# A change to a kernel

A Trainium2 kernel in raw Bass. Each change is traced through the code before it is run; then its result is given, and at the end why.

## The inputs

From the reference program:

~~~python
kernel_name = 'mk_decoder_preln_d1_seqx_r2_da12f2'
~~~

The reference program's inputs, by name, type and shape:

~~~text
x: float32 [8, 224, 512]
ctx_768: float32 [8, 750, 384]
L0_attn_w_qkv: float32 [2048, 512]
L0_attn_w_gated: float32 [1024, 512]
L0_attn_w_proj: float32 [512, 1024]
L0_attn_decay: float32 [8]
L0_xattn_Wq: float32 [512, 512]
L0_xattn_Wk: float32 [384, 512]
L0_xattn_Wv: float32 [384, 512]
L0_xattn_Wo: float32 [512, 512]
L0_xattn_bo: float32 [512]
L0_ffn_w1: float32 [2048, 512]
L0_ffn_b1: float32 [2048]
L0_ffn_w2: float32 [512, 2048]
L0_ffn_b2: float32 [512]
L0_ffn_gamma: float32 [512]
L0_ffn_beta: float32 [512]
~~~

## The kernel

This version passes the check below. Parts that the changes do not touch are left out, as marked.

~~~python
from contextlib import ExitStack
import numpy as np
import concourse.bass as bass
from concourse import mybir
F32 = mybir.dt.float32
F32R = mybir.dt.float32r
BF16 = mybir.dt.bfloat16
ALU = mybir.AluOpType
ACT = mybir.ActivationFunctionType
AX = mybir.AxisListType
NB, T, D = 8, 224, 512
TT = 112
H = 8
DK, DV = 64, 128
SC, DC = 750, 384
ST = 125
NST = SC // ST
KC = D // 128
CC = DC // 128
HID = 2048
HC = HID // 128
NTOK = NB * T
FT = NTOK // 128
EPS = 1e-5
MAGIC = 12582912.0
QK_SCALE = DK ** -0.5
NBIT = 8
SWAP = [i ^ 1 for i in range(32)]
def raw(ap):
    return ap.bitcast(F32)
def wait(eng, sem, value):
    if not isinstance(value, int) or value > 0:
        eng.wait_ge(sem, value)
def mm3(pe, out, l_hi, l_lo, r_hi, r_lo, start=True, stop=True):
    pe.matmul(out, l_hi, r_hi, start=start, stop=False)
    pe.matmul(out, l_hi, r_lo, start=False, stop=False)
    return pe.matmul(out, l_lo, r_hi, start=False, stop=stop)
def build(nc, x, ctx_t, wa, wp, wb, w1, w2, decay, bo, b1, b2, gamma, beta, ident, xpos, bits, out):
    g_scr = nc.dram_tensor("g_scr", (NB, 128, H, T), F32, kind="Internal").ap()
    pw_scr = nc.dram_tensor("pw_scr", (H, T + TT), F32, kind="Internal").ap()
    x1_scr = nc.dram_tensor("x1_scr", (NB, T, D), F32, kind="Internal").ap()
    x2_scr = nc.dram_tensor("x2_scr", (NB, T, D), F32, kind="Internal").ap()
# ... lines 43 to 45 left out
    with stack:
        def alloc(into, name, shape, dt):
            return into.enter_context(nc.sbuf_tensor(name, shape, dt))
        def sem(name):
            return stack.enter_context(nc.semaphore(name))
        P = stack.enter_context(nc.psum_tensor("psum", [128, 8, 512], F32))
        def bank_bf(k):
            return P[:, k, :].bitcast(BF16)
# ... lines 54 to 129 left out
        k_lo = alloc(pb, "k_lo", [128, KC, SC], F32R)
        v_cat = alloc(pb, "v_cat", [ST, NST, 4, 4, DK], F32R)
        ctx_raw = alloc(pb, "ctx_raw", [128, CC, SC], F32)
        o_f = alloc(pb, "o_f", [128, KC, T], F32)
# ... lines 134 to 148 left out
        prob = alloc(pb, "prob", [TT, 2, 2, SC], F32)
        pt_hi = alloc(pb, "pt_hi", [ST, 3, 2 * T], F32R)
        pt_lo = alloc(pb, "pt_lo", [ST, 3, 2 * T], F32R)
        pb.close()
        ph = ExitStack()
# ... lines 154 to 258 left out
        bv_hi_done = sem("bv_hi_done")
        bv_lo_done = sem("bv_lo_done")
        sc_full = sem("sc_full")
        max_done = sem("max_done")
        exp_done = sem("exp_done")
        pt_full = sem("pt_full")
        pt_hi_done = sem("pt_hi_done")
        pt_lo_done = sem("pt_lo_done")
        o_full = sem("o_full")
        o_tmp_done = sem("o_tmp_done")
        o_sum = sem("o_sum")
        r_inv = sem("r_inv")
        r_exp = sem("r_exp")
# ... lines 272 to 302 left out
        RING = (6, 7, 4, 5)
        A_LN0 = 1
        CONSTS = 16 * (3 + NBIT)
        D_STEPS = NBIT + 2
# ... lines 307 to 325 left out
            def load_x(b):
                sp.wait_ge(xn_done, 2 * b)
                sp.wait_ge(xt_full, 2 * b)
                sp.dma_start(xb[:, :, :], x[b].rearrange("(t p) d -> p t d", p=TT)).then_inc(x_in, 16)
            def store_g(b):
                sp.wait_ge(g_done, G0 + 4 * b + 4)
                sp.dma_start(g_scr[b], g_f[:, :, :]).then_inc(g_out, 16)
# ... lines 333 to 336 left out
        def a_pool():
# ... lines 338 to 343 left out
            pool.tensor_tensor(pw_bit, pw_dec, pw_exp, ALU.pow).then_inc(d_pow, 1)
            def ln(b):
                pool.wait_ge(ln_var, 2 * b + 2)
                pool.sem_inc(held_pool, 1)
                pool.tensor_scalar(ln_ve, ln_mv[:, :, 1], EPS, None, ALU.add).then_inc(ln_eps, 1)
                pool.wait_ge(ln_eps, b + 1)
                pool.tensor_tensor(ln_rs, ln_ve, mhalf[:TT, 0:2], ALU.pow).then_inc(ln_rstd, 1)
            def rot(b):
                for u in range(4):
                    pool.wait_ge(qk_raw_done, 4 * b + u + 1)
                    if u >= 2:
                        pool.wait_ge(qk_rot, 4 * b + u - 1)
                    table = tab[:, 2 * (u // 2), 2 * (u % 2):2 * (u % 2) + 2, :].rearrange("p c t -> p (c t)")
                    pool.tensor_tensor(qk_cos[:, u % 2, :], qk_raw[:, u % 2, :], table, ALU.mult).then_inc(qk_cos_done, 1)
            def gn(b):
                for t in range(2):
                    pool.wait_ge(gn_var, 16 * b + 8 * t + 8)
                    pool.sem_inc(held_pool, 1)
                    pool.tensor_scalar(gn_ve[:, t, :], gn_mv[:, t, :, 1], EPS, None, ALU.add).then_inc(gn_eps, 1)
                    pool.wait_ge(gn_eps, 2 * b + t + 1)
                    pool.tensor_tensor(gn_rs[:, t, :], gn_ve[:, t, :], mhalf[:TT, 0:H], ALU.pow).then_inc(gn_rstd, 1)
            ln(0)
            with pool.Fori(0, NB - 1) as b:
                rot(b)
                ln(b + 1)
                gn(b)
            rot(NB - 1)
# ... lines 371 to 383 left out
                def qk_copy(u):
                    act.wait_ge(qk_full, 4 * b + u + 1)
                    if u >= 2:
                        act.wait_ge(qk_shuf, 4 * b + u - 1)
                        act.wait_ge(qk_cos_done, 4 * b + u - 1)
                    act.activation(qk_raw[:, u % 2, :], P[:, RING[u], 0:2 * T], ACT.Copy).then_inc(qk_raw_done, 1)
                def qk_split(u):
                    act.wait_ge(qk_rot, 4 * b + u + 1)
                    act.activation(qk_hi[:, u // 2, 2 * (u % 2):2 * (u % 2) + 2, :].rearrange("p c t -> p (c t)"),
                                   qk_sin[:, u % 2, :], ACT.Copy).then_inc(qk_hi_done, 1)
                def v_split(u):
                    act.wait_ge(v_full, 4 * b + u + 1)
                    act.activation(v_hi[:, u // 2, (u % 2) * 512:(u % 2 + 1) * 512], P[:TT, RING[u], :], ACT.Copy).then_inc(v_hi_done, 1)
# ... lines 397 to 423 left out
        def a_dve():
            dve = nc.vector
            dve.sem_inc(g_done, G0)
            def ln(b):
                dve.wait_ge(x_in, 16 * b + 16)
                for t in range(2):
                    dve.bn_stats(ln_st[:, t, :], xb[:, t, :]).then_inc(ln_stats, 1)
                for t in range(2):
                    dve.wait_ge(ln_stats, 2 * b + t + 1)
                    dve.sem_inc(held_dve, 1)
                    dve.bn_aggr(ln_mv[:, t, :], ln_st[:, t, :]).then_inc(ln_var, 1)
                dve.wait_ge(ln_rstd, b + 1)
                for t in range(2):
                    dve.tensor_scalar(xb[:, t, :], xb[:, t, :], ln_mv[:, t, 0:1], ln_rs[:, t:t + 1], ALU.subtract, ALU.mult).then_inc(xn_done, 1)
            ln(0)
            for n in range(6):
                dve.wait_ge(wa_split_hi, n + 1)
# ... lines 441 to 453 left out
            dve.wait_ge(d_mat, 1)
            def body(b, prefetch):
                for t in range(2):
                    dve.wait_ge(xt_hi_done, 2 * b + t + 1)
# ... lines 458 to 481 left out
                for u in range(4):
                    dve.wait_ge(v_hi_done, 4 * b + u + 1)
                    half = slice((u % 2) * 512, (u % 2 + 1) * 512)
                    dve.tensor_tensor(v_lo[:, u // 2, half], P[:TT, RING[u], :], raw(v_hi[:, u // 2, half]), ALU.subtract).then_inc(v_lo_done, 1)
                if prefetch:
                    ln(b + 1)
                for h in range(H + 1):
                    if h < H:
# ... lines 490 to 561 left out
                def outputs(h):
                    pe.wait_ge(s_lo_done, 8 * b + h + 1)
                    if h == 0:
                        pe.wait_ge(nrm_done, A_LN0 + 2 * b)
                    cols, v = slice((h % 4) * DV, (h % 4 + 1) * DV), slice(h * DV, (h + 1) * DV)
                    mm3(pe, P[:TT, h // 4, cols], s_hi[:, h % 2, 0:TT], s_lo[:, h % 2, 0:TT], v_hi[:, 0, v], v_lo[:, 0, v])
                    mm3(pe, P[:TT, 2 + h // 4, cols], s_hi[:, h % 2, TT:T], s_lo[:, h % 2, TT:T], v_hi[:, 0, v], v_lo[:, 0, v], True, False)
                    mm3(pe, P[:TT, 2 + h // 4, cols], s_hi[:, h % 2, T:T + TT], s_lo[:, h % 2, T:T + TT], v_hi[:, 1, v], v_lo[:, 1, v],
                        False, True).then_inc(pv_done, 1)
# ... lines 571 to 592 left out
        WP_LOADS, WB_LOADS = 2, 4
        W_CUTS = [(0, 4), (4, 7), (7, 10), (10, 14)]
        F_PIECES = [(k, c) for k in range(2) for c in range(4)]
        W_USES = WP_LOADS + WB_LOADS + 2 * len(F_PIECES)
        def w_source(n):
            if n < WP_LOADS:
                return wp[n * 512:(n + 1) * 512, :].rearrange("(c p) n -> p c n", p=128), 4, 512
            if n < WP_LOADS + WB_LOADS:
                a, b = W_CUTS[n - WP_LOADS]
                return wb[a * 128:b * 128, :].rearrange("(c p) n -> p c n", p=128), b - a, 512
            k, c = F_PIECES[(n - WP_LOADS - WB_LOADS) % len(F_PIECES)]
            if k == 0:
                return w1[c * 128:(c + 1) * 128, :].rearrange("(c p) n -> p c n", p=128), 1, HID
            return w2[c * 512:(c + 1) * 512, :].rearrange("(c p) n -> p c n", p=128), 4, 512
        def w_place(n):
            _, chunks, width = w_source(n)
            return w_raw[:, n % 2, 0:chunks * width].rearrange("p (c n) -> p c n", c=chunks)
        def w_target(hi, n):
            if n < WP_LOADS:
                return (wp_hi if hi else wp_lo)[:, 4 * n:4 * n + 4, :]
            a, b = W_CUTS[n - WP_LOADS]
            return (wb_hi if hi else wb_lo)[:, a:b, :]
        N_SPLIT = WP_LOADS + WB_LOADS
# ... lines 616 to 625 left out
            def pair(j, last):
                for k in range(2):
                    sp.wait_ge(x1_done, X10 + 4 * j + 2 * k + 2)
                    sp.dma_start(x1_scr[2 * j + k].rearrange("(t p) d -> p t d", p=TT), xo[:, :, :]).then_inc(x1_out, 16)
                    if not last or k == 0:
                        sp.dma_start(xr[:, :, :], x[2 * j + k + 1].rearrange("(t p) d -> p t d", p=TT)).then_inc(xr_in, 16)
                    if not last:
                        sp.wait_ge(gs_lo, 2 * j + k + 1)
                        sp.dma_start(g_in[:, k, :, :], g_scr[2 * j + k + 2]).then_inc(g_back[k], 16)
# ... lines 635 to 637 left out
        def a2_pool():
            pool = nc.gpsimd
            pool.wait_ge(t_full, 4 * NB)
            pool.wait_ge(g_out, 16 * NB + 16)
            pool.memset(ones[:, :], 1.0).then_inc(ones_done, 1)
            for n in range(WP_LOADS, W_USES):
                pool.wait_ge(w_used[n % 2], n // 2)
                pool.dma_start(w_place(n), w_source(n)[0]).then_inc(w_in[n % 2], 16)
        def w_arrived(eng, n):
            if n < WP_LOADS:
                eng.wait_ge(wp_in[n], 16)
            else:
                eng.wait_ge(w_in[n % 2], 16 * (n // 2))
        def a2_act():
            act = nc.scalar
            def w_hi_part(n):
                w_arrived(act, n)
                act.activation(w_target(True, n), w_place(n), ACT.Copy).then_inc(w_hi_done, 1)
            def w_abs(m):
                n = N_SPLIT + m
                w_arrived(act, n)
                if m >= 1:
                    act.wait_ge(wf_abs, m)
                act.activation(w_t1[:, :], w_raw[:, n % 2, :], ACT.Abs, accum_out=w_sum[:, m:m + 1]).then_inc(wf_abs, 1)
                act.wait_ge(wf_abs, m + 1)
                act.sem_inc(w_used[n % 2], 1)
            for n in range(WP_LOADS):
                w_hi_part(n)
            for b in range(NB):
                act.wait_ge(g_back[b % 2], 16 * (b // 2 + 1))
                if b >= 2:
                    act.wait_ge(y_full, 2 * b - 2)
                act.activation(g_hi[:, b % 2, :, :], g_in[:, b % 2, :, :], ACT.Copy).then_inc(gs_hi, 1)
                if b < 4:
                    w_hi_part(WP_LOADS + b)
                elif b < 6:
                    for m in range(4 * (b - 4), 4 * (b - 4) + 4):
                        w_abs(m)
        def a2_dve():
            dve = nc.vector
            dve.sem_inc(x1_done, X10)
            def w_lo_part(n):
                dve.wait_ge(w_hi_done, n + 1)
                dve.tensor_tensor(w_target(False, n), w_place(n), raw(w_target(True, n)), ALU.subtract).then_inc(w_used[n % 2], 1)
            def f_quant(m):
                n = N_SPLIT + len(F_PIECES) + m
                k, c = F_PIECES[m]
                w_arrived(dve, n)
                if m >= 1:
                    dve.wait_ge(wf_q, 3 * m)
                dve.tensor_scalar(w_t1[:, :], w_raw[:, n % 2, :], wq_inv[:, k:k + 1], -1.0, ALU.mult, ALU.max).then_inc(wf_q, 1)
                dve.wait_ge(wf_q, 3 * m + 1)
                dve.sem_inc(w_used[n % 2], 1)
                dve.tensor_scalar(w_t1[:, :], w_t1[:, :], 1.0, MAGIC, ALU.min, ALU.add).then_inc(wf_q, 1)
                dve.wait_ge(wf_q, 3 * m + 2)
                dst = w1_q[:, c, :] if k == 0 else w2_q[:, 4 * c:4 * c + 4, :].rearrange("p c n -> p (c n)")
                dve.tensor_scalar(dst, w_t1[:, :], MAGIC, None, ALU.subtract).then_inc(wf_q, 1)
            def f_scale():
                dve.wait_ge(wf_abs, 8)
                dve.tensor_reduce(w_tot[:, :], w_sum[:, 0:8].rearrange("p (k c) -> p k c", k=2), AX.X, ALU.add).then_inc(wf_sum, 1)
                dve.wait_ge(wf_tot, 1)
                dve.tensor_scalar(w_mean[:, :], P[:, 4, 0:2], 1.0 / (D * HID), EPS, ALU.mult, ALU.max).then_inc(wf_scale, 1)
                dve.wait_ge(wf_scale, 1)
                dve.reciprocal(wq_inv[:, :], w_mean[:, :]).then_inc(wf_scale, 1)
                dve.wait_ge(wf_scale, 2)
            for n in range(WP_LOADS):
                w_lo_part(n)
            for b in range(NB):
                dve.wait_ge(gs_hi, b + 1)
                dve.tensor_tensor(g_lo[:, b % 2, :, :], g_in[:, b % 2, :, :], raw(g_hi[:, b % 2, :, :]), ALU.subtract).then_inc(gs_lo, 1)
                if b >= 1:
                    residual_a2(b - 1)
                if b < 4:
                    w_lo_part(WP_LOADS + b)
                if b == 6:
                    f_scale()
                if b >= 6:
                    for m in range(4 * (b - 6), 4 * (b - 6) + 4):
                        f_quant(m)
            residual_a2(NB - 1)
        def residual_a2(b):
            dve = nc.vector
            dve.wait_ge(xr_in, 16 * b + 16)
            if b >= 1:
                dve.wait_ge(x1_out, 16 * b)
            for t in range(2):
                dve.wait_ge(y_full, 2 * b + t + 1)
                dve.tensor_tensor(xo[:, t, :], P[:TT, 2 * (b % 2) + t, :], xr[:, t, :], ALU.add).then_inc(x1_done, 1)
        def a2_pe():
            pe = nc.tensor
            pe.wait_ge(w_used[0], 1)
            pe.wait_ge(w_used[1], 1)
            def pair(j):
                for k in range(2):
                    pe.wait_ge(gs_lo, 2 * j + k + 1)
                    for t in range(2):
                        pe.wait_ge(x1_done, 4 * j + 2 * k + t + 1)
                        tile = slice(t * TT, (t + 1) * TT)
                        for c in range(H):
                            m = mm3(pe, P[:TT, 2 * k + t, :], g_hi[:, k, c, tile], g_lo[:, k, c, tile], wp_hi[:, c, :], wp_lo[:, c, :],
                                    c == 0, c == H - 1)
                        m.then_inc(y_full, 1)
            with pe.Fori(0, NB // 2 - 1) as j:
                pair(j)
            pe.wait_ge(wf_sum, 1)
            pe.wait_ge(ones_done, 1)
            pe.matmul(P[:, 4, 0:2], ones[:, :], w_tot[:, :], start=True, stop=True).then_inc(wf_tot, 1)
            pair(NB // 2 - 1)
        X20 = 2
        NT = 3 * H
        K_WIDE = (376, 374)
        K_HALF = (slice(0, 376), slice(376, SC))
        KV_BANK = (6, 7, 4, 5)
        on_hi, on_lo = k_hi[:, :, 0:T], k_lo[:, :, 0:T]
        def score_row(t):
            return P[:TT, 2 * t:2 * t + 2, :].rearrange("p b n -> p (b n)")[:, 0:SC]
        def b_sync():
            sp = nc.sync
            sp.wait_ge(y_full, 2 * NB)
            sp.wait_ge(wf_q, 24)
            sp.wait_ge(x1_out, 16 * NB)
            sp.dma_start(bo_b[:, :], bo.rearrange("(a n) -> a n", a=1).broadcast_to([TT, D])).then_inc(bo_in, 16)
            sp.dma_start(xc[:, :, :], x1_scr[0].rearrange("(t p) d -> p t d", p=TT)).then_inc(b_x_in, 16)
            sp.dma_start(ctx_raw[:, :, :], ctx_t[0].rearrange("(c p) s -> p c s", p=128)).then_inc(c_in, 16)
            with sp.Fori(0, NB - 1) as b:
                sp.wait_ge(c_lo_done, 3 * b + 3)
                sp.dma_start(ctx_raw[:, :, :], ctx_t[b + 1].rearrange("(c p) s -> p c s", p=128)).then_inc(c_in, 16)
                sp.wait_ge(b_xbias, 2 * b + 2)
                sp.dma_start(xc[:, :, :], x1_scr[b + 1].rearrange("(t p) d -> p t d", p=TT)).then_inc(b_x_in, 16)
                b_store(b)
            b_store(NB - 1)
        def b_store(b):
            sp = nc.sync
            sp.wait_ge(x2_done, X20 + 2 * b + 2)
            sp.dma_start(x2_scr[b].rearrange("(t p) d -> p t d", p=TT), xs[:, :, :]).then_inc(x2_out, 16)
        def b_pool():
            pool = nc.gpsimd
            pool.sem_inc(x2_out, 16)
            def ln(b):
                pool.wait_ge(b_var, 2 * b + 2)
                pool.sem_inc(held_pool, 1)
                pool.tensor_scalar(bl_ve, bl_mv[:, :, 1], EPS, None, ALU.add).then_inc(b_eps, 1)
                pool.wait_ge(b_eps, b + 1)
                pool.tensor_tensor(bl_rs, bl_ve, mhalf[:TT, 0:2], ALU.pow).then_inc(b_rstd, 1)
            def residual(b):
                pool.wait_ge(x2_out, 16 * b + 16)
                for t in range(2):
                    pool.wait_ge(b_xn, 2 * b + t + 1)
                    pool.tensor_tensor(xs[:, t, :], xc[:, t, :], bo_b[:, :], ALU.add).then_inc(b_xbias, 1)
            ln(0)
            with pool.Fori(0, NB - 1) as b:
                residual(b)
                ln(b + 1)
            residual(NB - 1)
        def b_act():
            act = nc.scalar
            def x_hi(b):
                for t in range(2):
                    act.wait_ge(b_xt_full, 2 * b + t + 1)
                    act.activation(yt_hi[:, :, t * TT:(t + 1) * TT],
                                   P[:, 2 + t, 0:KC * TT].rearrange("p (c t) -> p c t", c=KC), ACT.Copy).then_inc(b_xt_hi, 1)
            def q_hi_part(b):
                for u in range(2):
                    act.wait_ge(b_q_full, 2 * b + u + 1)
                    act.activation(q_hi[:, 2 * u:2 * u + 2, :].rearrange("p c t -> p (c t)"), P[:, 4 + u, 0:2 * T], ACT.Copy,
                                   scale=QK_SCALE).then_inc(b_q_hi, 1)
            def c_hi_part(b, c):
                act.activation(c_hi[:, c, :], ctx_raw[:, c, :], ACT.Copy).then_inc(c_hi_done, 1)
            def body(b, prefetch):
                for u in range(8):
                    act.wait_ge(k_full, 8 * b + u + 1)
                    act.activation(k_hi[:, u // 2, K_HALF[u % 2]], P[:, KV_BANK[u % 4], 0:K_WIDE[u % 2]], ACT.Copy).then_inc(k_hi_done, 1)
                for s in range(NST):
                    act.wait_ge(bv_full, NST * b + s + 1)
                    act.activation(v_cat[:, s, :, 0:4:3, :], P[:ST, KV_BANK[s % 4], :].rearrange("p (c j d) -> p c j d", c=4, j=2),
                                   ACT.Copy).then_inc(bv_hi_done, 1)
                def exp(h, t):
                    act.wait_ge(max_done, 2 * H * b + 2 * h + t + 1)
                    if h >= 2:
                        act.wait_ge(pt_full, NT * b + 3 * h - 3)
                    act.activation(prob[:, h % 2, t, :], score_row(t), ACT.Exp,
                                   bias=negmax[:, t, h:h + 1], accum_out=rsum[:, t, h:h + 1]).then_inc(exp_done, 1)
                def pt_hi_part(h, g):
                    act.wait_ge(pt_full, NT * b + 3 * h + g + 1)
                    if h >= 1:
                        act.wait_ge(o_full, NT * b + 3 * h - 2 + g)
                    act.activation(pt_hi[:, g, :], P[:ST, 4 + g, 0:2 * T], ACT.Copy).then_inc(pt_hi_done, 1)
                def o_half(h):
                    act.wait_ge(o_full, NT * b + 3 * h + 3)
                    here, there = slice((h % 2) * DK, (h % 2 + 1) * DK), slice((1 - h % 2) * DK, (2 - h % 2) * DK)
                    act.activation(o_tmp[here, :], P[there, 7, (h % 2) * T:(h % 2 + 1) * T], ACT.Copy).then_inc(o_tmp_done, 1)
                exp(0, 0)
                exp(0, 1)
                for h in range(1, H):
                    exp(h, 0)
                    if h >= 2:
                        o_half(h - 2)
                    pt_hi_part(h - 1, 0)
                    pt_hi_part(h - 1, 1)
                    exp(h, 1)
                    pt_hi_part(h - 1, 2)
                o_half(H - 2)
                for g in range(3):
                    pt_hi_part(H - 1, g)
                for t in range(2):
                    act.wait_ge(r_full, 2 * b + t + 1)
                    act.activation(r_b[:, :, t * TT:(t + 1) * TT], P[:, t, 0:KC * TT].rearrange("p (c t) -> p c t", c=KC),
                                   ACT.Copy).then_inc(r_done, 1)
                if prefetch:
                    x_hi(b + 1)
                    act.wait_ge(c_in, 16 * b + 32)
                    c_hi_part(b + 1, 0)
                o_half(H - 1)
                if prefetch:
                    c_hi_part(b + 1, 1)
                act.wait_ge(on_f, b + 1)
                act.activation(on_hi, o_f[:, :, :], ACT.Copy).then_inc(on_hi_done, 1)
                if prefetch:
                    q_hi_part(b + 1)
                    c_hi_part(b + 1, 2)
            x_hi(0)
            act.wait_ge(c_in, 16)
            for c in range(CC):
                c_hi_part(0, c)
            q_hi_part(0)
            with act.Fori(0, NB - 1) as b:
                body(b, True)
            body(NB - 1, False)
        def b_dve():
            dve = nc.vector
            def ln(b):
                dve.wait_ge(b_x_in, 16 * b + 16)
                for t in range(2):
                    dve.bn_stats(bl_st[:, t, :], xc[:, t, :]).then_inc(b_stats, 1)
                for t in range(2):
                    dve.wait_ge(b_stats, 2 * b + t + 1)
                    dve.sem_inc(held_dve, 1)
                    dve.bn_aggr(bl_mv[:, t, :], bl_st[:, t, :]).then_inc(b_var, 1)
                dve.wait_ge(b_rstd, b + 1)
                for t in range(2):
                    dve.tensor_scalar(xn2[:, t, :], xc[:, t, :], bl_mv[:, t, 0:1], bl_rs[:, t:t + 1], ALU.subtract, ALU.mult).then_inc(b_xn, 1)
            def x_lo(b):
                for t in range(2):
                    tile = slice(t * TT, (t + 1) * TT)
                    dve.wait_ge(b_xt_hi, 2 * b + t + 1)
                    dve.tensor_tensor(yt_lo[:, :, tile], P[:, 2 + t, 0:KC * TT].rearrange("p (c t) -> p c t", c=KC),
                                      raw(yt_hi[:, :, tile]), ALU.subtract).then_inc(b_xt_lo, 1)
            def q_lo_part(b):
                for u in range(2):
                    dve.wait_ge(b_q_hi, 2 * b + u + 1)
                    dve.scalar_tensor_tensor(q_lo[:, 2 * u:2 * u + 2, :].rearrange("p c t -> p (c t)"), P[:, 4 + u, 0:2 * T], QK_SCALE,
                                             raw(q_hi[:, 2 * u:2 * u + 2, :]).rearrange("p c t -> p (c t)"), ALU.mult, ALU.subtract).then_inc(b_q_lo, 1)
            def c_lo_part(b, c):
                dve.wait_ge(c_hi_done, CC * b + c + 1)
                dve.tensor_tensor(c_lo[:, c, :], ctx_raw[:, c, :], raw(c_hi[:, c, :]), ALU.subtract).then_inc(c_lo_done, 1)
            def body(b, prefetch):
                for u in range(8):
                    half = K_HALF[u % 2]
                    dve.wait_ge(k_hi_done, 8 * b + u + 1)
                    dve.tensor_tensor(k_lo[:, u // 2, half], P[:, KV_BANK[u % 4], 0:K_WIDE[u % 2]], raw(k_hi[:, u // 2, half]), ALU.subtract).then_inc(k_lo_done, 1)
                for s in range(NST):
                    dve.wait_ge(bv_hi_done, NST * b + s + 1)
                    dve.tensor_tensor(v_cat[:, s, :, 1:3, :], P[:ST, KV_BANK[s % 4], :].rearrange("p (c j d) -> p c j d", c=4, j=2),
                                      raw(v_cat[:, s, :, 0:4:3, :]), ALU.subtract).then_inc(bv_lo_done, 1)
                def row_max(h, t):
                    dve.wait_ge(sc_full, 2 * H * b + 2 * h + t + 1)
                    dve.tensor_reduce(negmax[:, t, h:h + 1], score_row(t), AX.X, ALU.max, negate=True).then_inc(max_done, 1)
                def pt_lo_part(h, g):
                    dve.wait_ge(pt_hi_done, NT * b + 3 * h + g + 1)
                    dve.tensor_tensor(pt_lo[:, g, :], P[:ST, 4 + g, 0:2 * T], raw(pt_hi[:, g, :]), ALU.subtract).then_inc(pt_lo_done, 1)
                def o_add(h):
                    here = slice((h % 2) * DK, (h % 2 + 1) * DK)
                    dve.wait_ge(o_tmp_done, H * b + h + 1)
                    dve.tensor_tensor(o_f[here, h // 2, :], P[here, 7, (h % 2) * T:(h % 2 + 1) * T], o_tmp[here, :], ALU.add).then_inc(o_sum, 1)
                row_max(0, 0)
                row_max(0, 1)
                for h in range(1, H):
                    row_max(h, 0)
                    if h >= 2:
                        o_add(h - 2)
                    pt_lo_part(h - 1, 0)
                    pt_lo_part(h - 1, 1)
                    row_max(h, 1)
                    pt_lo_part(h - 1, 2)
                    if h == 4 and prefetch:
                        ln(b + 1)
                o_add(H - 2)
                dve.wait_ge(exp_done, 2 * H * (b + 1))
                dve.reciprocal(rinv, rsum).then_inc(r_inv, 1)
                dve.wait_ge(r_inv, b + 1)
                dve.tensor_copy(r_x[:, :, :, :].rearrange("p t h d -> p (t h) d"),
                                small2[:, 64:80].rearrange("p (n d) -> p n d", d=1).broadcast_to([TT, 2 * H, DK])).then_inc(r_exp, 1)
                for g in range(3):
                    pt_lo_part(H - 1, g)
                if prefetch:
                    x_lo(b + 1)
                o_add(H - 1)
                dve.wait_ge(r_done, 2 * b + 2)
                dve.wait_ge(o_sum, H * b + H)
                dve.tensor_tensor(o_f[:, :, :], o_f[:, :, :], r_b[:, :, :], ALU.mult).then_inc(on_f, 1)
                if prefetch:
                    c_lo_part(b + 1, 0)
                dve.wait_ge(on_hi_done, b + 1)
                dve.tensor_tensor(on_lo, o_f[:, :, :], raw(on_hi), ALU.subtract).then_inc(on_lo_done, 1)
                if prefetch:
                    c_lo_part(b + 1, 1)
                    q_lo_part(b + 1)
                    c_lo_part(b + 1, 2)
                for t in range(2):
                    dve.wait_ge(z_full, 2 * b + t + 1)
                    dve.wait_ge(b_xbias, 2 * b + t + 1)
                    dve.tensor_tensor(xs[:, t, :], P[:TT, t, :], xs[:, t, :], ALU.add).then_inc(x2_done, 1)
            dve.sem_inc(x2_done, X20)
            dve.wait_ge(bo_in, 16)
            ln(0)
            x_lo(0)
            for c in range(CC):
                c_lo_part(0, c)
            q_lo_part(0)
            with dve.Fori(0, NB - 1) as b:
                body(b, True)
            body(NB - 1, False)
        def b_pe():
            pe = nc.tensor
            WQ, WK, WV, WO = 0, 4, 7, 10
            def x_transposes(b):
                for t in range(2):
                    pe.wait_ge(b_xn, 2 * b + t + 1)
                    for c in range(KC):
                        m = pe.transpose(P[:, 2 + t, c * TT:(c + 1) * TT], xn2[:, t, c * 128:(c + 1) * 128], idn[:TT, :TT])
                    m.then_inc(b_xt_full, 1)
            def q_products(b):
                pe.wait_ge(b_xt_lo, 2 * b + 2)
                for u in range(2):
                    for j in range(2):
                        cols = slice((2 * u + j) * 128, (2 * u + j + 1) * 128)
                        for c in range(KC):
                            m = mm3(pe, P[:, 4 + u, j * T:(j + 1) * T], wb_hi[:, WQ + c, cols], wb_lo[:, WQ + c, cols],
                                    yt_hi[:, c, :], yt_lo[:, c, :], c == 0, c == KC - 1)
                    m.then_inc(b_q_full, 1)
            def body(b, prefetch):
                for u in range(8):
                    if 2 <= u < 4:
                        pe.wait_ge(b_q_lo, 2 * b + u - 1)
                    elif u >= 4:
                        pe.wait_ge(k_lo_done, 8 * b + u - 3)
                    cols, half = slice((u // 2) * 128, (u // 2 + 1) * 128), K_HALF[u % 2]
                    for c in range(CC):
                        if u == 0:
                            pe.wait_ge(c_lo_done, CC * b + c + 1)
                        m = mm3(pe, P[:, KV_BANK[u % 4], 0:K_WIDE[u % 2]], wb_hi[:, WK + c, cols], wb_lo[:, WK + c, cols],
                                c_hi[:, c, half], c_lo[:, c, half], c == 0, c == CC - 1)
                    m.then_inc(k_full, 1)
                for s in range(NST):
                    if s < 4:
                        pe.wait_ge(k_lo_done, 8 * b + 5 + s)
                    else:
                        pe.wait_ge(bv_lo_done, NST * b + s - 3)
                    keys = slice(s * ST, (s + 1) * ST)
                    for c in range(CC):
                        m = mm3(pe, P[:ST, KV_BANK[s % 4], :], c_hi[:, c, keys], c_lo[:, c, keys], wb_hi[:, WV + c, :], wb_lo[:, WV + c, :],
                                c == 0, c == CC - 1)
                    m.then_inc(bv_full, 1)
                def scores(h, t):
                    r, c, tile = slice((h % 2) * DK, (h % 2 + 1) * DK), h // 2, slice(t * TT, (t + 1) * TT)
                    if h >= 1:
                        pe.wait_ge(exp_done, 2 * H * b + 2 * h - 1 + t)
                    elif t == 0:
                        pe.wait_ge(x2_done, X20 + 2 * b)
                    for n, keys in enumerate((slice(0, 512), slice(512, SC))):
                        m = mm3(pe, P[:TT, 2 * t + n, 0:keys.stop - keys.start], q_hi[r, c, tile], q_lo[r, c, tile], k_hi[r, c, keys], k_lo[r, c, keys])
                    m.then_inc(sc_full, 1)
                def transposes(h):
                    pe.wait_ge(exp_done, 2 * H * b + 2 * h + 2)
                    for g in range(3):
                        if h >= 1:
                            pe.wait_ge(pt_lo_done, NT * b + 3 * h + g - 2)
                        elif g == 0:
                            pe.wait_ge(bv_lo_done, NST * b + NST)
                        for j in range(2):
                            for t in range(2):
                                s = 2 * g + j
                                m = pe.transpose(P[:ST, 4 + g, j * T + t * TT:j * T + (t + 1) * TT],
                                                 prob[:, h % 2, t, s * ST:(s + 1) * ST], idn[:TT, :TT])
                        m.then_inc(pt_full, 1)
                def outputs(h):
                    if h >= 2:
                        pe.wait_ge(o_sum, H * b + h - 1)
                    for g in range(3):
                        pe.wait_ge(pt_lo_done, NT * b + 3 * h + g + 1)
                        for s in (2 * g, 2 * g + 1):
                            v = v_cat[:, s, h // 2, 2 * (h % 2):2 * (h % 2) + 2, :].rearrange("p j d -> p (j d)")
                            q, o = slice((s % 2) * T, (s % 2 + 1) * T), slice((h % 2) * T, (h % 2 + 1) * T)
                            pe.matmul(P[:, 7, o], v, pt_hi[:, g, q], start=s == 0, stop=False)
                            m = pe.matmul(P[:, 7, o], v, pt_lo[:, g, q], start=False, stop=s == NST - 1)
                        m.then_inc(o_full, 1)
                scores(0, 0)
                scores(0, 1)
                for h in range(1, H):
                    scores(h, 0)
                    if h >= 2:
                        outputs(h - 2)
                    transposes(h - 1)
                    scores(h, 1)
                outputs(H - 2)
                transposes(H - 1)
                pe.wait_ge(r_exp, b + 1)
                for t in range(2):
                    for c in range(KC):
                        m = pe.transpose(P[:, t, c * TT:(c + 1) * TT], r_x[:, t, 2 * c:2 * c + 2, :].rearrange("p h d -> p (h d)"),
                                         idn[:TT, :TT])
                    m.then_inc(r_full, 1)
                if prefetch:
                    x_transposes(b + 1)
                outputs(H - 1)
                if prefetch:
                    q_products(b + 1)
                pe.wait_ge(on_lo_done, b + 1)
                for t in range(2):
                    tile = slice(t * TT, (t + 1) * TT)
                    for c in range(KC):
                        m = mm3(pe, P[:TT, t, :], on_hi[:, c, tile], on_lo[:, c, tile], wb_hi[:, WO + c, :], wb_lo[:, WO + c, :],
                                c == 0, c == KC - 1)
                    m.then_inc(z_full, 1)
            pe.wait_ge(x1_done, X10 + 2 * NB)
            x_transposes(0)
            q_products(0)
            with pe.Fori(0, NB - 1) as b:
                body(b, True)
            body(NB - 1, False)
        NV = 13
        Y0 = 1
        NH = 9
        def c_sync():
            sp = nc.sync
            sp.wait_ge(x2_out, 16 * NB + 16)
            sp.wait_ge(z_full, 2 * NB)
            sp.wait_ge(b_xbias, 2 * NB)
            for dst, src in ((gam_b, gamma), (bet_b, beta), (b1_b, b1), (b2_b, b2)):
                sp.dma_start(dst[:, :], src.rearrange("(a n) -> a n", a=1).broadcast_to([128, src.shape[0]])).then_inc(f_const, 16)
            for t in range(2):
                sp.dma_start(cx[:, t, :], x2_flat[t]).then_inc(f_in[t], 16)
            def step(j, k, last):
                t = 2 * j + k
                if not last:
                    sp.wait_ge(f_res, t + 1)
                    sp.dma_start(cx[:, k, :], x2_flat[t + 2]).then_inc(f_in[k], 16)
                sp.wait_ge(f_y, Y0 + t + 1)
                sp.dma_start(out_flat[t], cout[:, k, :]).then_inc(f_out[k], 16)
            with sp.Fori(0, FT // 2 - 1) as j:
                step(j, 0, False)
                step(j, 1, False)
            step(FT // 2 - 1, 0, True)
            step(FT // 2 - 1, 1, True)
            for k in range(2):
                sp.wait_ge(f_out[k], 16 * (FT // 2) + 16)
        def c_pool():
            pool = nc.gpsimd
            pool.wait_ge(x2_out, 16 * NB + 16)
            pool.wait_ge(z_full, 2 * NB)
            pool.sem_inc(f_out[0], 16)
            pool.sem_inc(f_out[1], 16)
            pool.memset(magic[:, :], MAGIC).then_inc(f_init, 1)
            pool.tensor_copy(idb[:, :], idn[:, :]).then_inc(f_init, 1)
            pool.wait_ge(f_const, 64)
            def normal(j, k):
                t = 2 * j + k
                for n in range(2):
                    pool.wait_ge(f_var, 2 * t + n + 1)
                    pool.sem_inc(held_pool, 1)
                    pool.tensor_scalar(cs[:, k, 16 + n:17 + n], cs[:, k, 13 + 2 * n:14 + 2 * n], EPS, None, ALU.add).then_inc(f_eps, 1)
                    pool.wait_ge(f_eps, 2 * t + n + 1)
                    pool.tensor_tensor(cs[:, k, 18 + n:19 + n], cs[:, k, 16 + n:17 + n], mhalf[:, 0:1], ALU.pow).then_inc(f_rstd, 1)
                pool.wait_ge(f_vec, NV * t + 6)
                pool.tensor_tensor(cn[:, k, :], cn[:, k, :], gam_b[:, :], ALU.mult).then_inc(f_gam, 1)
                pool.wait_ge(f_gam, 2 * t + 1)
                pool.tensor_tensor(cn[:, k, :], cn[:, k, :], bet_b[:, :], ALU.add).then_inc(f_gam, 1)
            def residual(j, k):
                pool.wait_ge(f_out[k], 16 * j + 16)
                pool.tensor_tensor(cout[:, k, :], cx[:, k, :], b2_b[:, :], ALU.add).then_inc(f_res, 1)
            normal(0, 0)
            normal(0, 1)
            with pool.Fori(0, FT // 2 - 1) as j:
                for k in range(2):
                    residual(j, k)
                    normal(j + 1, k)
            residual(FT // 2 - 1, 0)
            residual(FT // 2 - 1, 1)
        def c_act():
            act = nc.scalar
            act.wait_ge(f_init, 2)
            def x_out(j, k):
                t = 2 * j + k
                act.wait_ge(f_xt_full, t + 1)
                act.activation(xq_t[:, k, :, :].rearrange("p c n -> p (c n)"), bank_bf(6)[:, 0:512], ACT.Copy).then_inc(f_xt, 1)
            def hidden(j, k):
                t = 2 * j + k
                for q in range(4):
                    act.wait_ge(f_h, 4 * t + q + 1)
                    act.activation(h_g[:, k, q * 512:(q + 1) * 512], h_f[:, k, q * 512:(q + 1) * 512], ACT.Gelu).then_inc(f_gelu, 1)
                act.wait_ge(f_hs, NH * t + 8)
                act.wait_ge(f_gelu, 4 * t + 4)
                for n in range(2):
                    act.activation(h_f[:, k, n * 1024:(n + 1) * 1024], h_g[:, k, n * 1024:(n + 1) * 1024], ACT.Identity,
                                   bias=magic[:, 0:1], scale=cs[:, k, 40:41]).then_inc(f_round, 1)
            def h_out(j, k):
                t = 2 * j + k
                for n in range(2):
                    act.wait_ge(f_ht_full, 2 * t + n + 1)
                    act.activation(hq_t[:, k, 8 * n:8 * n + 8, :].rearrange("p c n -> p (c n)"), bank_bf(4 + n), ACT.Copy).then_inc(f_ht, 1)
            def step(j, k, more):
                hidden(j, k)
                if more:
                    x_out(j + (k + 1) // 2, (k + 1) % 2)
                h_out(j, k)
            x_out(0, 0)
            with act.Fori(0, FT // 2 - 1) as j:
                step(j, 0, True)
                step(j, 1, True)
            step(FT // 2 - 1, 0, True)
            step(FT // 2 - 1, 1, False)
        def c_dve():
            dve = nc.vector
            dve.wait_ge(f_const, 64)
            dve.sem_inc(f_y, Y0)
            def normal(j, k, part):
                t = 2 * j + k
                v, base = cs[:, k, :], NV * t
                if part == 0:
                    dve.wait_ge(f_in[k], 16 * j + 16)
                    dve.bn_stats(v[:, 0:6], cx[:, k, :]).then_inc(f_vec, 1)
                    dve.wait_ge(f_vec, base + 1)
                    dve.sem_inc(held_dve, 1)
                    dve.bn_aggr(v[:, 12:14], v[:, 0:6]).then_inc(f_vec, 1)
                    dve.wait_ge(f_vec, base + 2)
                    dve.sem_inc(f_var, 1)
                elif part == 1:
                    dve.wait_ge(f_rstd, 2 * t + 1)
                    dve.tensor_scalar(cn[:, k, :], cx[:, k, :], v[:, 12:13], v[:, 18:19], ALU.subtract, ALU.mult).then_inc(f_vec, 1)
                    dve.wait_ge(f_vec, base + 3)
                    dve.bn_stats(v[:, 6:12], cn[:, k, :]).then_inc(f_vec, 1)
                    dve.wait_ge(f_vec, base + 4)
                    dve.sem_inc(held_dve, 1)
                    dve.bn_aggr(v[:, 14:16], v[:, 6:12]).then_inc(f_vec, 1)
                    dve.wait_ge(f_vec, base + 5)
                    dve.sem_inc(f_var, 1)
                elif part == 2:
                    dve.wait_ge(f_rstd, 2 * t + 2)
                    dve.tensor_scalar(cn[:, k, :], cn[:, k, :], v[:, 14:15], v[:, 19:20], ALU.subtract, ALU.mult).then_inc(f_vec, 1)
                else:
                    dve.wait_ge(f_gam, 2 * t + 2)
                    dve.tensor_reduce(v[:, 20:21], cn[:, k, :], AX.X, ALU.max, apply_absolute_value=True).then_inc(f_vec, 1)
                    dve.wait_ge(f_vec, base + 7)
                    dve.tensor_scalar(v[:, 21:22], v[:, 20:21], EPS, None, ALU.max).then_inc(f_vec, 1)
                    dve.wait_ge(f_vec, base + 8)
                    dve.reciprocal(v[:, 22:23], v[:, 21:22]).then_inc(f_vec, 1)
                    dve.wait_ge(f_vec, base + 9)
                    dve.tensor_scalar(v[:, 23:24], v[:, 22:23], 127.0, None, ALU.mult).then_inc(f_vec, 1)
                    dve.tensor_scalar(v[:, 24:25], v[:, 21:22], 1.0 / 127.0, w_mean[:, 0:1], ALU.mult, ALU.mult).then_inc(f_vec, 1)
                    dve.wait_ge(f_vec, base + 11)
                    dve.tensor_scalar(cr[:, k, :], cn[:, k, :], v[:, 23:24], MAGIC, ALU.mult, ALU.add).then_inc(f_vec, 1)
                    dve.wait_ge(f_vec, base + 12)
                    dve.tensor_scalar(xq[:, k, :], cr[:, k, :], MAGIC, 127.0, ALU.subtract, ALU.min).then_inc(f_vec, 1)
            def piece(j, k, q):
                t = 2 * j + k
                cols = slice(q * 512, (q + 1) * 512)
                dve.wait_ge(f_h_full, 4 * t + q + 1)
                dve.scalar_tensor_tensor(h_f[:, k, cols], P[:, q, :], cs[:, k, 24:25], b1_b[:, cols], ALU.mult, ALU.add).then_inc(f_h, 1)
# ... lines 1206 to 1290 left out
        def _(sp):
            a_sync()
            a2_sync()
            b_sync()
            c_sync()
        @block.gpsimd
        def _(pool):
            a_pool()
            a2_pool()
            b_pool()
            c_pool()
        @block.scalar
        def _(act):
            a_act()
            a2_act()
            b_act()
            c_act()
        @block.vector
        def _(dve):
            a_dve()
            a2_dve()
            b_dve()
            c_dve()
        @block.tensor
        def _(pe):
            a_pe()
            a2_pe()
            b_pe()
            c_pe()
# ... lines 1320 to 1334 left out
def kernel(x, ctx_768, L0_attn_w_qkv, L0_attn_w_gated, L0_attn_w_proj, L0_attn_decay, L0_xattn_Wq, L0_xattn_Wk,
# ... lines 1336 to 1351 left out
    for name, a in arrays.items():
        a = np.ascontiguousarray(a)
        data[f"in_{name}"] = a
        args.append(nc.dram_tensor(f"in_{name}", a.shape, mybir.dt.from_np(a.dtype), kind="ExternalInput").ap())
    out = nc.dram_tensor("out", (NB, T, D), F32, kind="ExternalOutput").ap()
# ... lines 1357 to 1359 left out
~~~

## The check

Each version is built for the chip and then run in the instruction-level simulator with its race detector on. The run must end, and the outputs must be finite and agree with the reference within bounds. A version can fail by a data race, a semaphore race, a deadlock, NaN or inf, wrong values, a read of memory that it has not written, or a refusal by the build. The simulator fills memory that was never written with NaN and refuses most reads of bytes that still belong to an earlier tile.

## Change 1, to the kernel above

~~~diff
--- before.py
+++ after.py
@@ -824,18 +824,20 @@
                     act.activation(pt_hi[:, g, :], P[:ST, 4 + g, 0:2 * T], ACT.Copy).then_inc(pt_hi_done, 1)
                 def o_half(h):
                     act.wait_ge(o_full, NT * b + 3 * h + 3)
+                    if h >= 2:
+                        act.wait_ge(o_sum, H * b + h - 1)
                     here, there = slice((h % 2) * DK, (h % 2 + 1) * DK), slice((1 - h % 2) * DK, (2 - h % 2) * DK)
                     act.activation(o_tmp[here, :], P[there, 7, (h % 2) * T:(h % 2 + 1) * T], ACT.Copy).then_inc(o_tmp_done, 1)
                 exp(0, 0)
                 exp(0, 1)
                 for h in range(1, H):
                     exp(h, 0)
+                    pt_hi_part(h - 1, 0)
+                    pt_hi_part(h - 1, 1)
+                    pt_hi_part(h - 1, 2)
+                    exp(h, 1)
                     if h >= 2:
                         o_half(h - 2)
-                    pt_hi_part(h - 1, 0)
-                    pt_hi_part(h - 1, 1)
-                    exp(h, 1)
-                    pt_hi_part(h - 1, 2)
                 o_half(H - 2)
                 for g in range(3):
                     pt_hi_part(H - 1, g)
@@ -913,12 +915,12 @@
                 row_max(0, 1)
                 for h in range(1, H):
                     row_max(h, 0)
+                    pt_lo_part(h - 1, 0)
+                    pt_lo_part(h - 1, 1)
+                    pt_lo_part(h - 1, 2)
+                    row_max(h, 1)
                     if h >= 2:
                         o_add(h - 2)
-                    pt_lo_part(h - 1, 0)
-                    pt_lo_part(h - 1, 1)
-                    row_max(h, 1)
-                    pt_lo_part(h - 1, 2)
                     if h == 4 and prefetch:
                         ln(b + 1)
                 o_add(H - 2)
~~~

### Trace

1. Hunks in order.
 - `o_half(h)`: for `h >= 2` a new `act.wait_ge(o_sum, H * b + h - 1)` before the write of `o_tmp` and the read of PSUM bank 7.
 - ACT loop: per h the order becomes `exp(h,0)`, `pt_hi_part(h-1, 0..2)`, `exp(h,1)`, `o_half(h-2)`. Touches prob, negmax, rsum, pt_hi, banks 0-6, bank 7, o_tmp.
 - DVE loop: `row_max(h,0)`, `pt_lo_part(h-1, 0..2)`, `row_max(h,1)`, `o_add(h-2)`. Touches negmax, pt_lo, banks 0-6, bank 7, o_tmp, o_f.
 - PE is untouched: `scores(h,0)`, `outputs(h-2)`, `transposes(h-1)`, `scores(h,1)`.

2. Does the new wait count correctly? o_sum gains one per `o_add`, H=8 per batch. `o_half(2)` at b=0 waits for 1, meaning `o_add(0)` is done, the previous reader of `o_tmp[0:64]`. `o_half(7)` waits for 6, meaning `o_add(5)`. At b=1, `o_half(2)` waits for 9. Heads 0 and 1 have no such wait, but `o_add(7)` of batch b feeds o_sum and on_f, and ACT waits `on_f` at `b + 1` before its next body. The o_tmp reuse closes. The only incrementer is DVE, in order.

3. Deadlock? Middle trip h=4, b=0.
 - PE `scores(4,0)` needs exp_done 7, `exp(3,0)`. `outputs(2)` needs o_sum 1 and pt_lo_done 7..9, from DVE trip 3. `transposes(3)` needs exp_done 8 and those pt_lo counts. `scores(4,1)` needs exp_done 8.
 - ACT `exp(4,0)` needs max_done 9 and pt_full 9. `pt_hi_part(3,g)` needs pt_full 10+g and o_full 7+g, all from PE trip 4. `exp(4,1)` needs max_done 10.
 - DVE `row_max(4,1)` sits behind `pt_lo_part(3,2)`, which needs only pt_hi_done 12, already issued by ACT before `exp(4,1)`. Then `o_half(2)` needs o_full 9 and o_sum 1; `o_add(2)` needs o_tmp_done 3.
 No cycle. First trip h=1 has no o parts. Last trip h=7 ends with `o_half(5)`/`o_add(5)`, then `o_half(6)`/`o_add(6)`; `outputs(6)` needs o_sum 5, `o_add(4)` from trip 6. Closed.

4. Are banks 4-6 and pt buffers still safe with the third part moved up? `pt_lo_part` waits pt_hi_done for its own piece, `transposes` waits pt_lo_done before rewriting bank 4+g, and `pt_hi_part` waits o_full before overwriting pt_hi. `pt_lo_part(h-1,g)` rests on that same o_full through pt_hi_done. Closed.

5. Who keeps PE off bank 7 while ACT and DVE read it? `outputs(h)` writes `P[:, 7, o]` with o alternating halves of the one bank; `o_half` and `o_add` read `P[.., 7, ..]`. Bytes of heads 0 and 1 are disjoint. The Trainium skill's PSUM page says two engines on one bank and quadrant collide even at disjoint columns, without arbitration, so bank order is needed.

6. Old order, trip h=2: ACT issued `o_half(0)` before `pt_hi_part(1,0)`, and DVE issued `o_add(0)` before `pt_lo_part(1,0)`. PE `outputs(1)`, in trip 3, waits `pt_lo_done` at 4, the increment of `pt_lo_part(1,0)`. Those queues are strict FIFO and `o_add(0)` itself waits for `o_half(0)`, so that wait stood behind both bank 7 readers.

7. New order, trip h=2, b=0: `pt_lo_part(1,0..2)` completes pt_lo_done 4..6 before `row_max(2,1)`, `exp(2,1)`, `o_half(0)` and `o_add(0)`. What else holds `outputs(1)`? `if h >= 2` skips the o_sum wait for head 1. Ahead of it on PE, `scores(2,1)` waits exp_done 4, and `scores(3,0)` waits exp_done 5, which is `exp(2,0)`. None needs `exp(2,1)`, o_tmp_done 1 or o_sum 1. So PE can write bank 7 columns 224:448 on all partitions while ACT reads partitions 64:128, columns 0:224, or DVE reads partitions 0:64.

8. Does a later trip gain an edge? `outputs(3)` in trip 5 waits o_sum 2, i.e. `o_add(1)`; the readers at issue are `o_half(2)` and `o_add(2)`, o_sum 3. Again uncovered. At the tail, `outputs(7)` waits pt_lo_done 22, behind `o_add(6)` in DVE, so that one is covered; `outputs(6)` waits pt_lo_done 19 and o_sum 5, while `o_add(5)` makes o_sum 6, so it is not.

9. Is the overlap real in time? After `pt_lo_part(1,2)`, DVE and ACT still run a 750-wide max and exp before `o_half(0)`, while PE has `scores(2,1)` and `scores(3,0)` and is then free. Same-half overwrite is guarded by o_sum, so values and liveness hold; the fault is the missing bank order.

10. Forecast: a bank 7 conflict between `outputs(h-1)` on PE and `o_half(h-2)` / `o_add(h-2)`, present from head 1 of the first batch, reported as a data race. No other fault was found in the printed lines.

Verdict before the run: it fails with a data race (chance of passing: 8 in 100).

### Result

The version failed with a data race.

~~~text
PsumBankConflict: PSUM bank conflict (core 0): Activation READ(psum) and the earlier PE WRITE(psum) both use PSUM bank 7, partitions 64-95, and nothing orders them: the earlier instruction is PE instruction #3729 and engine Activation is only synchronized with PE instructions through #3711.
Prior Instruction I-3939 :  PE Matmult out=[dt.float32@psum_set+3808:[[4096, 128], [1, 224]]] in=[dt.float32r@pt_lo_set+1120:[[1344, 125], [1, 224]], dt.float32r@v_cat_set+5248:[[6144, 125], [1, 128]]] start_tensor_calc=False stop_tensor_calc=True tile_size=(128, 128) tile_position=(0, 0)  update:S[o_full]++1
Current Instruction I-908 : ACT Activation wait:S[o_full]>=R[Activation_tmp_874] out=[dt.float32@o_tmp_set:[[224, 64], [1, 224]]] in=[dt.float32@psum_set+265728:[[4096, 64], [1, 224]], 0, 1, 0] func=ActivationFunctionType.Copy  update:S[o_tmp_done]++1
~~~

## Trying a fix

Step 7 found it: PE #3729 is the last matmul of `outputs(1)`, writing bank 7 columns 224:448, and I-908 is `o_half(0)` reading partitions 64:128. Step 8's later heads share the slip. A repair can hold `outputs(h)` until `o_add(h - 1)` completes, from head 1.

~~~diff
--- before.py
+++ after.py
@@ -1024,6 +1024,6 @@
                         m.then_inc(pt_full, 1)
                 def outputs(h):
-                    if h >= 2:
-                        pe.wait_ge(o_sum, H * b + h - 1)
+                    if h >= 1:
+                        pe.wait_ge(o_sum, H * b + h)
                     for g in range(3):
                         pe.wait_ge(pt_lo_done, NT * b + 3 * h + g + 1)
~~~

`o_add(h - 1)` raises `o_sum` to `H * b + h` and itself waits for `o_half(h - 1)`, so both readers of bank 7 finish before PE writes it. In PE trip h, `outputs(h - 2)` needs `o_add(h - 3)`, which DVE reaches in trip h - 1 from products PE has already issued, so no cycle forms. The tail needs counts 6 and 7, both reachable. The remaining risk is a second fault hidden by the first stop. Chance of passing: 92 in 100.

The patched version passed the check.

The patched version passed, and the patch cures the fault: the new wait orders PE behind both bank 7 readers for every head from 1, and the change's new order of parts stays. It gives up the overlap of `outputs(h)` with `o_half(h - 1)` and `o_add(h - 1)`, and with the work ahead of them in their queues. The change's added `o_sum` wait in `o_half` was redundant even before the patch: `outputs(h)` already waited for that same count, and `o_half(h)` waits for its `o_full`; no run tested its removal. It was not run on a chip.

## Why change 1 failed

The deciding rule is order per PSUM bank and quadrant, even between disjoint columns, from the message and the Trainium skill's PSUM page. Before the change, both readers stood ahead of the `pt_lo_done` increment that the next head's `outputs` needs, so no `o_sum` wait was needed for the bank. By that page an overlap on a chip raises `PSUM_COLLISION` and corrupts reads, so a run on a chip can go wrong too where the two accesses meet (not run).

The trace in hindsight. The forecast was right, and step 7 decided it. Step 8 also holds. Step 9 is right that `o_sum` guards the bytes against a same-half overwrite, but its conclusion that values hold does not carry to a chip, where a colliding read can return wrong data. The message settles the ACT pair for head 1; the DVE pair with `o_add` and the later heads were not reported separately.

To carry over. When accesses to a PSUM bank move later on their engine, check whether the next access to that bank and quadrant by another engine was held only by a semaphore incremented after them, even if it touches other columns.
